# A change to a kernel

A Trainium2 kernel in Tile for eight cores. Each change is traced through the code before it is run; then its result is given, and at the end why.

## The inputs

From the reference program:

~~~python
kernel_name = 'mk_adaln_ffn_d1_seqx_r4_720240'
~~~

The reference program's inputs, by name, type and shape, before any split over the cores:

~~~text
x: bfloat16 [8, 256, 512]
cond_2048: bfloat16 [8, 512]
L0_cond_Wq: bfloat16 [256, 256]
L0_cond_Wk: bfloat16 [256, 256]
L0_cond_Wv: bfloat16 [256, 256]
L0_cond_b: bfloat16 [1]
L0_ffn_w1: bfloat16 [2048, 512]
L0_ffn_b1: bfloat16 [2048]
L0_ffn_ln_g: bfloat16 [2048]
L0_ffn_ln_b: bfloat16 [2048]
L0_ffn_w2: bfloat16 [512, 2048]
L0_ffn_b2: bfloat16 [512]
~~~

## The kernel

This version passes the check below.

~~~python
import contextlib
from concourse import bass, mybir
from concourse.kernels.custom_comms.mesh import tile_mesh_allgather_device
AF = mybir.ActivationFunctionType
ALU = mybir.AluOpType
AX = mybir.AxisListType
BF = mybir.dt.bfloat16
F32 = mybir.dt.float32
F16 = mybir.dt.float16
I16 = mybir.dt.int16
ENG = mybir.EngineType
NCORE = 8
RG = [list(range(NCORE))]
C = 256
T = 512
INNER = 2048
EPS = 1e-5
QFLOOR = 1e-5 * (1e-5 ** 0.5)
F16_MAGIC = 1536.0
NG = 4
R, J = 64, 2
W, D = INNER // J, T // J
def input_shard_spec():
    s = ("core_a", "core_b", "hbm")
    return {
        "x": (s, None, None),
        "cond_2048": (s, None),
        "L0_ffn_w1": (s, None),
        "L0_ffn_w2": (None, s),
    }
def kernel(tc, ins, outs):
    nc = tc.nc
    V, S, G, PE = nc.vector, nc.scalar, nc.gpsimd, nc.tensor
    out = outs[0]
    x, mask = ins["x"], ins["cond_2048"]
    with contextlib.ExitStack() as st:
        cp = st.enter_context(tc.sbuf_pool(name="const", bufs=1))
        wp = st.enter_context(tc.sbuf_pool(name="work", bufs=2))
        ps_s = st.enter_context(tc.psum_pool(name="ps_s", bufs=2))
        ps_av = st.enter_context(tc.psum_pool(name="ps_av", bufs=1))
        ps_m = st.enter_context(tc.psum_pool(name="ps_m", bufs=3))
        st.enter_context(tc.manual_schedule(engines={ENG.PE, ENG.Activation, ENG.DVE, ENG.Pool}))
        cache = {}
        def tile(name, shape, dt):
            if name not in cache:
                cache[name] = cp.tile(shape, dt, name=name)
            return cache[name]
        def misc(shape, dt, name):
            return ps_m.tile(shape, dt, name=name, tag="misc")
        wq = {n: tile("w_" + n, [128, 2, C], BF) for n in ("Wq", "Wk", "Wv")}
        xs = tile("xs", [128, 2, T], BF)
        w1s = tile("w1s", [128, 2, T], BF)
        w2s = tile("w2s", [128, 4, 256], BF)
        mrow = tile("mrow", [4, 128], BF)
        def load_w(e, n, ob):
            e.dma_start(out=wq[n][:, ob], in_=ins["L0_cond_" + n][ob * 128:(ob + 1) * 128, :])
        load_w(nc.sync, "Wq", 0)
        load_w(nc.scalar, "Wk", 0)
        for a in range(2):
            (nc.sync, nc.scalar)[a].dma_start(out=xs[:, a], in_=x[0, a * 128:(a + 1) * 128, :])
        nc.sync.dma_start(out=wq["Wv"][:], in_=ins["L0_cond_Wv"].rearrange("(a p) c -> p a c", p=128))
        nc.sync.dma_start(out=mrow[:], in_=mask.rearrange("o (a p) -> (o a) p", p=128))
        load_w(nc.scalar, "Wq", 1)
        load_w(nc.scalar, "Wk", 1)
        nc.sync.dma_start(out=w1s[:], in_=ins["L0_ffn_w1"].rearrange("(a p) t -> p a t", p=128))
        nc.sync.dma_start(out=w2s[:], in_=ins["L0_ffn_w2"].rearrange("(a p) t -> p a t", p=128))
        ident = tile("ident", [128, 128], BF)
        identf = tile("identf", [128, 128], F32)
        ident16 = tile("ident16", [128, 128], F16)
        ones = tile("ones", [128, 128], F32)
        warm = tile("warm", [128, T], BF)
        nhalf = tile("nhalf", [128, 1], F32)
        nmagic = tile("nmagic", [128, 1], F32)
        bsum = tile("bsum", [128, 128], F32)
        swap = tile("swap", [128, 128], F32)
        wTq = tile("wTq", [128, 2, C], BF)
        wTk = tile("wTk", [128, 2, C], BF)
        hmask = tile("hmask", [128, 8], F32)
        wTv = tile("wTv", [128, 2, C], BF)
        vaug = tile("vaug", [128, 4, 16, 32], BF)
        V.memset(warm[:], 0.0)
        G.memset(ones[:], 1.0)
        G.affine_select(identf[:], ones[:], pattern=[[-1, 128]], compare_op=ALU.is_equal,
                        fill=0.0, base=0, channel_multiplier=1)
        V.tensor_copy(ident[:], identf[:])
        V.tensor_reduce(hmask[:], identf[:].rearrange("p (h d) -> p h d", d=16), AX.X, ALU.add)
        G.memset(vaug[:].rearrange("p a b c -> p (a b c)"), 0.0)
        G.memset(nhalf[:], -0.5)
        G.memset(nmagic[:], -F16_MAGIC)
        G.tensor_copy(ident16[:], identf[:])
        bv = bsum[:].rearrange("p (j r) -> p j r", j=J)
        G.tensor_tensor(bv, identf[:, 0:R].unsqueeze(1).to_broadcast([128, J, R]),
                        identf[:, R:2 * R].unsqueeze(1).to_broadcast([128, J, R]), ALU.add)
        G.tensor_tensor(swap[:], bsum[:], identf[:], ALU.subtract)
        wps = ps_s.tile([128, 2, T], F32, name="sc", tag="sc")
        def warm_up(n):
            for i in range(n):
                PE.matmul(wps[:, 0], warm[:, :128], warm[:], start=True, stop=True)
        def w_transposed(n, ob, dst, evac):
            p = misc([128, 2, 128], BF, "wT_ps")
            for cb in range(2):
                PE.transpose(p[:, cb], wq[n][:, ob, cb * 128:(cb + 1) * 128], ident[:])
            evac(dst[:, :, ob * 128:(ob + 1) * 128], p[:])
        QT = tile("QT", [128, 2, T], BF)
        KT = tile("KT", [128, 2, T], BF)
        KZ = tile("KZ", [128, 16, T], BF)
        def proj(hg, w, dst):
            p = misc([128, T], F32, "pj_ps")
            for kc in range(2):
                PE.matmul(p[:], w[:, kc, hg * 128:(hg + 1) * 128], xs[:, kc], start=kc == 0, stop=kc == 1)
            return lambda evac: evac(dst[:, hg], p[:])
        def k_heads(E, *hs):
            for h in hs:
                E.tensor_scalar(KZ[:, h], KT[:, h // 8], hmask[:, h % 8:h % 8 + 1], None, ALU.mult)
        mcol = tile("mcol", [128, 4], F32)
        def mask_column():
            p = misc([128, 4], BF, "mcol_ps")
            PE.transpose(p[:], mrow[:], ident[:4, :4])
            V.tensor_copy(mcol[:], p[:])
            V.tensor_copy(vaug[:, :, :, 16:17], mcol[:].unsqueeze(2).unsqueeze(3).to_broadcast([128, 4, 16, 1]))
        def vproj(tt):
            p = misc([128, C], F32, "v_ps")
            for kc in range(2):
                PE.matmul(p[:], xs[:, kc, tt * 128:(tt + 1) * 128], wTv[:, kc], start=kc == 0, stop=kc == 1)
            V.tensor_scalar(vaug[:, tt, :, 0:16], p[:].rearrange("p (h d) -> p h d", d=16),
                            mcol[:, tt:tt + 1], None, ALU.mult)
        asum = tile("asum", [128, 2], F32)
        W1T = tile("W1T", [128, 8, 4, 256], BF)
        W2T = tile("W2T", [128, 8, 2, T], BF)
        wmean = tile("wmean", [128, 2], F32)
        wm127 = tile("wm127", [128, 2], F32)
        asums = tile("asums", [128, 8, 2], F32)
        thr = tile("thr", [128, 2], F32)
        nthr = tile("nthr", [128, 2], F32)
        def weight_sum(i, w):
            V.tensor_reduce(asum[:, i:i + 1], w[:].rearrange("p a b -> p (a b)"), AX.X, ALU.add,
                            apply_absolute_value=True)
        def weight_means():
            p = misc([128, 8, 2], F32, "as_ps")
            PE.matmul(p[:], ones[:], asums[:], start=True, stop=True)
            V.tensor_reduce(wmean[:], p[:].rearrange("p r f -> p f r"), AX.X, ALU.add)
            V.tensor_scalar(wmean[:], wmean[:], 1.0 / (INNER * T), 1e-5, ALU.mult, ALU.max)
            V.tensor_scalar(thr[:], wmean[:], 0.5, None, ALU.mult)
            V.tensor_scalar(nthr[:], wmean[:], -0.5, None, ALU.mult)
            V.tensor_scalar(wm127[:], wmean[:], 1.0 / 127.0, None, ALU.mult)
        def ternary(i, w):
            pos = wp.tile([128, 1024], BF, name="pos")
            neg = wp.tile([128, 1024], BF, name="neg")
            tern = tile(f"tern{i}", [128, 1024], BF)
            wf = w[:].rearrange("p a b -> p (a b)")
            V.tensor_scalar(pos[:], wf, thr[:, i:i + 1], None, ALU.is_gt)
            V.tensor_scalar(neg[:], wf, nthr[:, i:i + 1], None, ALU.is_lt)
            V.tensor_tensor(tern[:], pos[:], neg[:], ALU.subtract)
        def ternary_T(i, nb):
            p = misc([128, 1024], BF, "tern_ps")
            tv = cache[f"tern{i}"][:].rearrange("p (a b) -> p a b", a=nb)
            nk = 1024 // nb // 128
            pv = p[:].rearrange("p (k b) -> p k b", k=nk)
            for a in range(nb):
                for k in range(nk):
                    PE.transpose(pv[:, k, a * 128:(a + 1) * 128], tv[:, a, k * 128:(k + 1) * 128], ident[:])
            V.tensor_copy(tile(f"mine{i}", [128, 1024], BF)[:], p[:])
        def weights_exchange(i):
            dst = (W1T, W2T)[i]
            tile_mesh_allgather_device(tc, dst[:].rearrange("p r k c -> p r (k c)"), cache[f"mine{i}"][:],
                                       "R p f -> S p R f", replica_groups=RG)
        def late(out_ap, in_ap):
            nc.sync.dma_start(out=out_ap, in_=in_ap)
        b1 = tile("b1", [128, INNER], BF)
        lng = tile("lng", [128, W], BF)
        lnb = tile("lnb", [128, W], BF)
        xr = tile("xr", [128, NG, D], BF)
        br = tile("br", [128, D], BF)
        xb = tile("xb", [128, NG, D], F32)
        def late_loads():
            late(b1[:], ins["L0_ffn_b1"][:].unsqueeze(0).to_broadcast([128, INNER]))
            for t, n in ((lng, "L0_ffn_ln_g"), (lnb, "L0_ffn_ln_b")):
                for j in range(J):
                    late(t[j * R:(j + 1) * R, :], ins[n][j * W:(j + 1) * W].unsqueeze(0).to_broadcast([R, W]))
            for j in range(J):
                sl, dl = slice(j * R, (j + 1) * R), slice(j * D, (j + 1) * D)
                late(xr[sl], x[0].rearrange("(g r) t -> r g t", r=R)[:, :, dl])
                late(br[sl], ins["L0_ffn_b2"][dl].unsqueeze(0).to_broadcast([R, D]))
        def residual():
            G.tensor_tensor(xb[:], xr[:], br[:].unsqueeze(1).to_broadcast([128, NG, D]), ALU.add)
        steps = [(sg, kt, hp) for sg in range(4) for kt in range(4) for hp in range(2)]
        scs, avs, pts = {}, {}, {}
        def scores(n):
            if n >= len(steps):
                return
            sg, kt, hp = steps[n]
            scs[n] = ps_s.tile([128, 2, T], F32, name="sc", tag="sc")
            for hh in range(2):
                h = sg * 4 + hp * 2 + hh
                PE.matmul(scs[n][:, hh], KZ[:, h, kt * 128:(kt + 1) * 128], QT[:, h // 8, :], start=True, stop=True)
        def exp(n):
            pts[n] = wp.tile([128, 2, T], BF, name="pt", bufs=4)
            S.activation(pts[n][:], scs.pop(n)[:], AF.Exp, scale=0.25)
        def values(n):
            sg, kt, hp = steps[n]
            if (kt, hp) == (0, 0):
                avs[sg] = ps_av.tile([128, 4, 4, 32], F32, name="av", tag="av")
            pt = pts.pop(n)
            for hh in range(2):
                h = hp * 2 + hh
                for qt in range(4):
                    PE.matmul(avs[sg][:, qt, h, :], pt[:, hh, qt * 128:(qt + 1) * 128], vaug[:, kt, sg * 4 + h, :],
                              start=(kt == 0 and h == 0 and qt == 0), stop=kt == 3, skip_group_check=True)
        def col(g, name):
            return tile(f"{name}{g}", [128, 1], F32)[:]
        def normalize(g):
            p = avs[g]
            yT = tile(f"yT{g}", [128, 4, R], BF)
            rec = wp.tile([128, 4, 4, 1], F32, name="rec")
            V.reciprocal(rec[:], p[:, :, :, 16:17])
            V.tensor_tensor(yT[:].rearrange("p q (h d) -> p q h d", d=16), p[:, :, :, 0:16],
                            rec[:].to_broadcast([128, 4, 4, 16]), ALU.mult)
        def quant(qs, amax):
            V.tensor_scalar(qs, amax, QFLOOR, 1.0 / 127.0, ALU.max, ALU.mult)
            V.reciprocal(qs, qs)
        ycs = {}
        def rows(g):
            yc = misc([128, T], BF, "yc_ps")
            for qt in range(4):
                for j in range(J):
                    PE.transpose(yc[j * R:(j + 1) * R, qt * 128:(qt + 1) * 128], cache[f"yT{g}"][:, qt], ident[:])
            V.tensor_reduce(col(g, "am"), yc[:], AX.X, ALU.max, apply_absolute_value=True)
            quant(col(g, "qs"), col(g, "am"))
            ycs[g] = yc
        def rows_sq(g):
            S.activation(tile(f"ja{g}", [128, T], BF)[:], ycs[g][:], AF.Square, accum_out=col(g, "ssq"))
        def quantize(g):
            qb = misc([128, R], F32, "qb_ps")
            PE.matmul(qb[:], col(g, "qs")[:R].to_broadcast([R, 128]), identf[:R, :R], start=True, stop=True)
            yi = wp.tile([128, 4, R], I16, name="yi")
            V.tensor_tensor(yi[:], cache[f"yT{g}"][:], qb[:].unsqueeze(1).to_broadcast([128, 4, R]), ALU.mult)
            V.tensor_copy(tile(f"xq{g}", [128, 4, R], BF)[:], yi[:])
        def rsqrt(dst, msq, n):
            G.tensor_scalar(dst, msq, 1.0 / n, EPS, ALU.mult, ALU.add)
            G.tensor_tensor(dst, dst, nhalf[:], ALU.pow)
        def dequant(dq, amax, k):
            V.tensor_scalar(dq, dq, amax, 1e-5, ALU.mult, ALU.max)
            V.tensor_scalar(dq, dq, wm127[:, k:k + 1], None, ALU.mult)
        def scale1_pool(g):
            rsqrt(col(g, "dq"), col(g, "ssq"), T)
        def scale1(g):
            dequant(col(g, "dq"), col(g, "am"), 0)
            V.reciprocal(col(g, "rdq"), col(g, "dq"))
            V.tensor_scalar(tile(f"dg{g}", [128, R], BF)[:], ident[:, :R], col(g, "rdq"), None, ALU.mult)
            V.tensor_scalar(col(g, "hd"), col(g, "dq"), 0.5, None, ALU.mult)
        f1ps = {}
        def ffn1(g, c, ks, wide=False):
            if ks[0] == 0:
                if wide:
                    f1ps[g, c] = ps_s.tile([128, 512], F32, name="f1_ps", tag="sc")[:]
                else:
                    f1ps[g, c] = misc([128, 512], F32, "f1_ps")[:]
            p = f1ps[g, c]
            for k in ks:
                for j in range(J):
                    c0 = j * W + c * 512
                    if k < 4:
                        lhsT, rhs = cache[f"xq{g}"][:, k], W1T[:, c0 // 256:c0 // 256 + 2, k, :]
                    else:
                        lhsT, rhs = cache[f"dg{g}"][:], b1[:, c0:c0 + 512]
                    PE.matmul(p[j * R:(j + 1) * R], lhsT, rhs, start=k == 0, stop=k == 4)
        ths = {}
        def tanh(g, c):
            p = f1ps[g, c]
            th = wp.tile([128, 512], BF, name="th", bufs=3)
            S.activation(th[:], p, AF.Tanh, scale=col(g, "hd"))
            ths[g, c] = th
        def umul(g, c):
            V.scalar_tensor_tensor(tile(f"u{g}{c}", [128, 512], BF)[:], ths[g, c][:], 1.0, f1ps[g, c],
                                   ALU.add, ALU.mult)
        def gelu_table():
            S.activation(tile("gt", [128, 1], F32)[:], nhalf[:], AF.Gelu)
        def sums(g, c):
            return tile(f"sm{g}{c}", [128, 2], F32)[:]
        def gpart(g, c):
            return tile(f"g{g}{c}", [128, 512], BF)[:]
        def gelu(g, *cs):
            for c in cs or (0, 1):
                S.activation(gpart(g, c), cache[f"u{g}{c}"][:], AF.Gelu, scale=col(g, "hd"),
                             accum_out=sums(g, c)[:, 0:1])
        def gelu_sq(g, *cs):
            for c in cs or (0, 1):
                S.activation(tile(f"jb{g}", [128, W], BF)[:, :512], gpart(g, c), AF.Square,
                             accum_out=sums(g, c)[:, 1:2])
        def row_stats(g):
            for c in range(2):
                V.scalar_tensor_tensor(tile(f"jb{g}", [128, W], BF)[:, :512], gpart(g, c), 1.0, gpart(g, c),
                                       ALU.mult, ALU.mult, accum_out=sums(g, c)[:, 1:2])
        def ln_stats(g):
            p = misc([128, 2], F32, "xs_ps")
            for c in range(2):
                PE.matmul(p[:], bsum[:], sums(g, c), start=c == 0, stop=c == 1)
            nmu, e2, var = col(g, "nmu"), col(g, "e2"), col(g, "var")
            V.tensor_scalar(nmu, p[:, 0:1], -1.0 / INNER, None, ALU.mult)
            V.tensor_scalar(e2, p[:, 1:2], 1.0 / INNER, EPS, ALU.mult, ALU.add)
            V.scalar_tensor_tensor(var, nmu, nmu, e2, ALU.mult, ALU.subtract, reverse1=True)
            G.tensor_tensor(var, var, nhalf[:], ALU.pow)
        def ln_norm(g):
            hn = tile(f"hn{g}", [128, W], BF)
            for c in range(2):
                V.tensor_scalar(hn[:, c * 512:(c + 1) * 512], gpart(g, c), col(g, "nmu"), col(g, "var"),
                                ALU.add, ALU.mult)
        def ln_gain(g, E):
            E.tensor_tensor(cache[f"hn{g}"][:], cache[f"hn{g}"][:], lng[:], ALU.mult)
        def ln_bias(g, E):
            E.tensor_tensor(cache[f"hn{g}"][:], cache[f"hn{g}"][:], lnb[:], ALU.add)
        def absmax(g):
            V.tensor_reduce(col(g, "a2"), cache[f"hn{g}"][:], AX.X, ALU.max, apply_absolute_value=True)
        def amax(g):
            p = misc([128, 1], F32, "am_ps")
            PE.matmul(p[:], swap[:], col(g, "a2"), start=True, stop=True)
            V.tensor_scalar(col(g, "am2"), p[:], col(g, "a2"), None, ALU.max)
            quant(col(g, "q2"), col(g, "am2"))
        def hn_sq(g):
            S.activation(tile(f"jb{g}", [128, W], BF)[:], cache[f"hn{g}"][:], AF.Square, accum_out=col(g, "s2"))
        def scale2_pool(g):
            p = misc([128, 1], F32, "xs_ps")
            PE.matmul(p[:], bsum[:], col(g, "s2"), start=True, stop=True)
            V.tensor_scalar(col(g, "d2"), p[:], 1.0 / INNER, EPS, ALU.mult, ALU.add)
            G.tensor_tensor(col(g, "d2"), col(g, "d2"), nhalf[:], ALU.pow)
        def scale2(g):
            dequant(col(g, "d2"), col(g, "am2"), 1)
        NB = W // 128
        HB = NB // 2
        def hq(g):
            for c in range(2):
                V.tensor_scalar(tile(f"hq{g}{c}", [128, 512], F16)[:], cache[f"hn{g}"][:, c * 512:(c + 1) * 512],
                                col(g, "q2"), F16_MAGIC, ALU.mult, ALU.add)
        def busy(n):
            p = misc([128, 512], F32, "busy_ps")
            for i in range(n):
                PE.matmul(p[:], ident[:], xs[:, 0], start=True, stop=True)
        def hT(g, c, E, wide=False):
            if wide:
                p = ps_s.tile([128, HB, 128], F16, name="hT_ps", tag="sc")
            else:
                p = misc([128, HB, 128], F16, "hT_ps")
            for b in range(HB):
                PE.transpose(p[:, b], cache[f"hq{g}{c}"][:, b * 128:(b + 1) * 128], ident16[:])
            t = tile(f"hT{g}{c}", [128, HB, 128], BF)
            if E is V:
                V.tensor_scalar(t[:], p[:], -F16_MAGIC, None, ALU.add)
            else:
                S.activation(t[:], p[:], AF.Identity, bias=nmagic[:])
        f2ps = {}
        def ffn2(g, pool="sc", cs=(0, 1)):
            if 0 in cs:
                if pool == "sc":
                    f2ps[g] = ps_s.tile([128, D], F32, name="f2_ps", tag="sc")
                else:
                    f2ps[g] = ps_av.tile([128, D], F32, name="f2_ps", tag="av")
            p = f2ps[g]
            for c in cs:
                for b in range(HB):
                    for j in range(J):
                        it = j * NB + c * HB + b
                        for jj in range(J):
                            PE.matmul(p[jj * R:(jj + 1) * R], cache[f"hT{g}{c}"][:, b, j * R:(j + 1) * R],
                                      W2T[:, it // 2, it % 2, jj * D:(jj + 1) * D],
                                      start=(c, b, j) == (0, 0, 0), stop=(c, b, j) == (1, HB - 1, J - 1))
        def output(g):
            V.scalar_tensor_tensor(tile(f"o{g}", [128, D], BF)[:], f2ps[g][:], col(g, "d2"), xb[:, g],
                                   ALU.mult, ALU.add)
        oall = [tile(f"oall{g}", [128, 8, D], BF) for g in range(NG)]
        def send(cc, g):
            cc.remote_dma_broadcast_einops(oall[g][:], cache[f"o{g}"][:], remote_sem=cc.sems[g],
                                           repeat="R p f -> S p R f")
            cc.wait_inc(cc.sems[g], 16, acquire=[oall[g][:]])
            for j in range(J):
                (nc.sync, nc.scalar if g == 3 else nc.sync)[j].dma_start(
                    out=out[:, g * R:(g + 1) * R, j * D:(j + 1) * D].rearrange("b r d -> r b d"),
                    in_=oall[g][j * R:(j + 1) * R])
        warm_up(4)
        w_transposed("Wq", 0, wTq, V.tensor_copy)
        w_transposed("Wk", 0, wTk, S.copy)
        warm_up(2)
        eq = proj(0, wTq, QT)
        ek = proj(0, wTk, KT)
        eq(S.copy)
        ek(V.tensor_copy)
        k_heads(V, 0, 1)
        for ob in range(2):
            w_transposed("Wv", ob, wTv, V.tensor_copy)
        k_heads(V, 2, 3)
        k_heads(G, 4, 5, 6, 7)
        scores(0)
        scores(1)
        mask_column()
        vproj(0)
        weight_sum(0, w1s)
        vproj(1)
        weight_sum(1, w2s)
        tile_mesh_allgather_device(tc, asums[:], asum[:], "R p f -> S p R f", replica_groups=RG)
        def project(hg, w, dst):
            proj(hg, w, dst)(V.tensor_copy)
        pieces = []
        def run(f, *a):
            pieces.append((f, a))
            f(*a)
        L = lambda f, *a: (lambda: f(*a))
        P = lambda f, *a: (lambda: run(f, *a))
        def F(g, c, *ks):
            return P(ffn1, g, c, ks)
        plan = {
            0: [L(w_transposed, "Wq", 1, wTq, V.tensor_copy)],
            1: [L(vproj, 2), L(w_transposed, "Wk", 1, wTk, V.tensor_copy)],
            2: [L(vproj, 3), L(project, 1, wTq, QT)],
            3: [L(project, 1, wTk, KT), L(k_heads, G, 12, 13)],
            4: [weight_means, L(ternary, 0, w1s)],
            7: [L(k_heads, V, 8, 9)],
            8: [L(ternary_T, 0, 2), L(weights_exchange, 0)],
            9: [P(rows, 0)],
            10: [L(ternary, 1, w2s)],
            11: [P(rows_sq, 0), P(scale1_pool, 0), P(quantize, 0)],
            12: [L(k_heads, V, 10, 11), P(scale1, 0)],
            13: [L(ternary_T, 1, 4), L(weights_exchange, 1)],
            14: [F(0, 0, 0)],
            15: [F(0, 0, 1, 2), residual],
            16: [F(0, 0, 3), L(k_heads, V, 14, 15)],
            17: [F(0, 0, 4), P(rows, 1)],
            18: [P(tanh, 0, 0), P(umul, 0, 0), F(0, 1, 0, 1), P(quantize, 1)],
            19: [P(rows_sq, 1), P(scale1_pool, 1), F(0, 1, 2, 3)],
            20: [F(0, 1, 4), P(scale1, 1)],
            21: [F(1, 0, 0)],
            22: [P(tanh, 0, 1), P(umul, 0, 1), F(1, 0, 1, 2)],
            23: [F(1, 0, 3)],
            24: [F(1, 0, 4)],
            25: [P(tanh, 1, 0), P(umul, 1, 0), F(1, 1, 0, 1, 2), P(rows, 2)],
            26: [P(quantize, 2), F(1, 1, 3, 4)],
            27: [P(rows_sq, 2), P(scale1_pool, 2), P(tanh, 1, 1), P(umul, 1, 1), P(gelu, 0), P(gelu, 1),
                 F(2, 0, 0, 1, 2, 3), P(scale1, 2), F(2, 0, 4), F(2, 1, 0, 1, 2, 3, 4), P(gelu_sq, 1),
                 P(row_stats, 0), P(ln_stats, 0), P(ln_norm, 0), P(ln_gain, 0, V)],
            28: [P(tanh, 2, 0), P(ln_stats, 1), P(ln_bias, 0, G), P(ln_norm, 1), P(ln_gain, 1, V), P(umul, 2, 0)],
            29: [P(tanh, 2, 1), P(ln_bias, 1, G), P(umul, 2, 1)],
            30: [P(absmax, 0)],
            31: [],
        }
        late_loads()
        for n in range(32):
            exp(n)
            scores(n + 2)
            if n % 8 == 0 and n:
                normalize(n // 8 - 1)
            values(n)
            for piece in plan.get(n, ()):
                piece()
        normalize(3)
        gelu_table()
        run(amax, 0)
        run(hq, 0)
        run(rows, 3)
        run(rows_sq, 3)
        run(gelu, 2)
        run(gelu_sq, 2, 0)
        run(hT, 0, 0, V)
        run(scale1_pool, 3)
        run(quantize, 3)
        run(hT, 0, 1, V)
        run(scale1, 3)
        run(ffn1, 3, 0, (0, 1, 2, 3), True)
        run(absmax, 1)
        run(ffn1, 3, 0, (4,), True)
        run(ffn1, 3, 1, (0, 1, 2, 3, 4), True)
        run(tanh, 3, 0)
        run(umul, 3, 0)
        run(gelu_sq, 2, 1)
        run(tanh, 3, 1)
        run(gelu, 3, 0)
        run(gelu_sq, 3, 0)
        run(ln_stats, 2)
        run(umul, 3, 1)
        run(gelu, 3, 1)
        run(gelu_sq, 3, 1)
        run(ln_norm, 2)
        run(amax, 1)
        run(hq, 1)
        run(hT, 1, 0, S)
        run(hT, 1, 1, S)
        run(ln_gain, 2, V)
        run(ln_bias, 2, V)
        ffn2(0, "av")
        run(absmax, 2)
        hn_sq(0)
        ln_stats(3)
        amax(2)
        hq(2)
        ffn2(1)
        hn_sq(1)
        scale2_pool(0)
        ln_norm(3)
        hT(2, 0, S)
        scale2(0)
        output(0)
        hT(2, 1, S)
        ln_gain(3, V)
        ln_bias(3, V)
        absmax(3)
        hn_sq(3)
        scale2_pool(1)
        ffn2(2, "av", (0,))
        amax(3)
        hq(3)
        ffn2(2, "av", (1,))
        scale2_pool(3)
        hT(3, 0, V)
        hT(3, 1, S)
        scale2(1)
        output(1)
        hn_sq(2)
        with tc.collective(replica_groups=RG, shared_outs=[o[:] for o in oall], sems=NG) as cc:
            send(cc, 0)
            send(cc, 1)
            ffn2(3)
            scale2_pool(2)
            scale2(3)
            scale2(2)
            output(2)
            send(cc, 2)
            output(3)
            send(cc, 3)
~~~

## The check

Each version is built for the chip and then run in the instruction-level simulator with its race detector on. The run must end, and the outputs must be finite and agree with the reference within bounds. A version can fail by a data race, a semaphore race, a deadlock, NaN or inf, wrong values, a read of memory that it has not written, or a refusal by the build. The simulator fills memory that was never written with NaN and refuses most reads of bytes that still belong to an earlier tile. Tile gives a tile its slot at its first write; tiles of one tag take their slots in the order in which the code first writes them, while other ready work may be reordered; a deadlock over slots is found when the kernel is built. The race detector takes semaphore waits and drains, with what follows from them, as order. Queue order serves between TensorE's matmuls and transposes, except in the row-tile case below; on another engine it does not order a compute instruction's write after an earlier compute instruction's read, whatever the distance. It also counts as data races, when nothing orders them, two engines on one PSUM bank and 32-partition quadrant, reads included; two matmuls from different row tiles of one tiling mode into one bank and quadrant; and two Pool instructions in which different Q7 cores both read or both write the same 16 partitions, the cores being counted from each operand's start partition. A wait on an engine's compute instruction covers its earlier compute instructions. Most reads of SBUF or PSUM bytes last written under another tensor's name are refused, padding included.

## Change 1, to the kernel above

~~~diff
--- before.py
+++ after.py
@@ -70,6 +70,7 @@
         ones = tile("ones", [128, 128], F32)
         warm = tile("warm", [128, T], BF)
         nhalf = tile("nhalf", [128, 1], F32)
+        onesb = tile("onesb", [128, 1], BF)
         nmagic = tile("nmagic", [128, 1], F32)
         bsum = tile("bsum", [128, 128], F32)
         swap = tile("swap", [128, 128], F32)
@@ -86,6 +87,7 @@
         V.tensor_reduce(hmask[:], identf[:].rearrange("p (h d) -> p h d", d=16), AX.X, ALU.add)
         G.memset(vaug[:].rearrange("p a b c -> p (a b c)"), 0.0)
         G.memset(nhalf[:], -0.5)
+        G.memset(onesb[:], 1.0)
         G.memset(nmagic[:], -F16_MAGIC)
         G.tensor_copy(ident16[:], identf[:])
         bv = bsum[:].rearrange("p (j r) -> p j r", j=J)
@@ -160,10 +162,18 @@
                 for k in range(nk):
                     PE.transpose(pv[:, k, a * 128:(a + 1) * 128], tv[:, a, k * 128:(k + 1) * 128], ident[:])
             V.tensor_copy(tile(f"mine{i}", [128, 1024], BF)[:], p[:])
-        def weights_exchange(i):
-            dst = (W1T, W2T)[i]
-            tile_mesh_allgather_device(tc, dst[:].rearrange("p r k c -> p r (k c)"), cache[f"mine{i}"][:],
-                                       "R p f -> S p R f", replica_groups=RG)
+        oall = [tile(f"oall{g}", [128, 8, D], BF) for g in range(NG)]
+        exchange = contextlib.ExitStack()
+        ccs = []
+        def open_exchange():
+            shared = [W1T[:], W2T[:]] + [o[:] for o in oall]
+            ccs.append(exchange.enter_context(tc.collective(replica_groups=RG, shared_outs=shared, sems=2 + NG)))
+        def weights_send(i):
+            ccs[0].remote_dma_broadcast_einops((W1T, W2T)[i][:].rearrange("p r k c -> p r (k c)"),
+                                               cache[f"mine{i}"][:], remote_sem=ccs[0].sems[i],
+                                               repeat="R p f -> S p R f")
+        def weights_wait(i):
+            ccs[0].wait_inc(ccs[0].sems[i], 16, acquire=[(W1T, W2T)[i][:]])
         def late(out_ap, in_ap):
             nc.sync.dma_start(out=out_ap, in_=in_ap)
         b1 = tile("b1", [128, INNER], BF)
@@ -191,8 +201,13 @@
             sg, kt, hp = steps[n]
             scs[n] = ps_s.tile([128, 2, T], F32, name="sc", tag="sc")
             for hh in range(2):
-                h = sg * 4 + hp * 2 + hh
-                PE.matmul(scs[n][:, hh], KZ[:, h, kt * 128:(kt + 1) * 128], QT[:, h // 8, :], start=True, stop=True)
+                h = sg * 4 + hp + 2 * hh
+                if n == 0:
+                    PE.matmul(scs[n][:, hh], KT[h * 16:h * 16 + 16, 0, :128], QT[h * 16:h * 16 + 16, 0, :],
+                              start=True, stop=True)
+                else:
+                    PE.matmul(scs[n][:, hh], KZ[:, h, kt * 128:(kt + 1) * 128], QT[:, h // 8, :],
+                              start=True, stop=True)
         def exp(n):
             pts[n] = wp.tile([128, 2, T], BF, name="pt", bufs=4)
             S.activation(pts[n][:], scs.pop(n)[:], AF.Exp, scale=0.25)
@@ -202,7 +217,7 @@
                 avs[sg] = ps_av.tile([128, 4, 4, 32], F32, name="av", tag="av")
             pt = pts.pop(n)
             for hh in range(2):
-                h = hp * 2 + hh
+                h = hp + 2 * hh
                 for qt in range(4):
                     PE.matmul(avs[sg][:, qt, h, :], pt[:, hh, qt * 128:(qt + 1) * 128], vaug[:, kt, sg * 4 + h, :],
                               start=(kt == 0 and h == 0 and qt == 0), stop=kt == 3, skip_group_check=True)
@@ -227,22 +242,27 @@
             V.tensor_reduce(col(g, "am"), yc[:], AX.X, ALU.max, apply_absolute_value=True)
             quant(col(g, "qs"), col(g, "am"))
             ycs[g] = yc
-        def rows_sq(g):
-            S.activation(tile(f"ja{g}", [128, T], BF)[:], ycs[g][:], AF.Square, accum_out=col(g, "ssq"))
+        def squares(g):
+            yT = cache[f"yT{g}"]
+            G.tensor_tensor(tile(f"ysq{g}", [128, 4, R], BF)[:], yT[:], yT[:], ALU.mult)
+        qbs = {}
+        def row_sums(g):
+            p = qbs[g] = misc([128, R + 1], F32, "qb_ps")
+            for qt in range(4):
+                PE.matmul(p[:, R:], cache[f"ysq{g}"][:, qt].unsqueeze(1).to_broadcast([128, J, R]), onesb[:],
+                          start=qt == 0, stop=qt == 3)
         def quantize(g):
-            qb = misc([128, R], F32, "qb_ps")
-            PE.matmul(qb[:], col(g, "qs")[:R].to_broadcast([R, 128]), identf[:R, :R], start=True, stop=True)
+            row_sums(g)
+            qb = qbs[g]
+            PE.matmul(qb[:, :R], col(g, "qs")[:R].to_broadcast([R, 128]), identf[:R, :R], start=True, stop=True)
             yi = wp.tile([128, 4, R], I16, name="yi")
-            V.tensor_tensor(yi[:], cache[f"yT{g}"][:], qb[:].unsqueeze(1).to_broadcast([128, 4, R]), ALU.mult)
+            V.tensor_tensor(yi[:], cache[f"yT{g}"][:], qb[:, :R].unsqueeze(1).to_broadcast([128, 4, R]), ALU.mult)
+            V.tensor_scalar(col(g, "dq"), qb[:, R:], 1.0 / T, EPS, ALU.mult, ALU.add)
+            G.tensor_tensor(col(g, "dq"), col(g, "dq"), nhalf[:], ALU.pow)
             V.tensor_copy(tile(f"xq{g}", [128, 4, R], BF)[:], yi[:])
-        def rsqrt(dst, msq, n):
-            G.tensor_scalar(dst, msq, 1.0 / n, EPS, ALU.mult, ALU.add)
-            G.tensor_tensor(dst, dst, nhalf[:], ALU.pow)
         def dequant(dq, amax, k):
             V.tensor_scalar(dq, dq, amax, 1e-5, ALU.mult, ALU.max)
             V.tensor_scalar(dq, dq, wm127[:, k:k + 1], None, ALU.mult)
-        def scale1_pool(g):
-            rsqrt(col(g, "dq"), col(g, "ssq"), T)
         def scale1(g):
             dequant(col(g, "dq"), col(g, "am"), 0)
             V.reciprocal(col(g, "rdq"), col(g, "dq"))
@@ -366,11 +386,13 @@
         def output(g):
             V.scalar_tensor_tensor(tile(f"o{g}", [128, D], BF)[:], f2ps[g][:], col(g, "d2"), xb[:, g],
                                    ALU.mult, ALU.add)
-        oall = [tile(f"oall{g}", [128, 8, D], BF) for g in range(NG)]
-        def send(cc, g):
-            cc.remote_dma_broadcast_einops(oall[g][:], cache[f"o{g}"][:], remote_sem=cc.sems[g],
+        def send(g):
+            cc = ccs[0]
+            cc.remote_dma_broadcast_einops(oall[g][:], cache[f"o{g}"][:], remote_sem=cc.sems[2 + g],
                                            repeat="R p f -> S p R f")
-            cc.wait_inc(cc.sems[g], 16, acquire=[oall[g][:]])
+        def store(g):
+            cc = ccs[0]
+            cc.wait_inc(cc.sems[2 + g], 16, acquire=[oall[g][:]])
             for j in range(J):
                 (nc.sync, nc.scalar if g == 3 else nc.sync)[j].dma_start(
                     out=out[:, g * R:(g + 1) * R, j * D:(j + 1) * D].rearrange("b r d -> r b d"),
@@ -383,12 +405,14 @@
         ek = proj(0, wTk, KT)
         eq(S.copy)
         ek(V.tensor_copy)
-        k_heads(V, 0, 1)
+        w_transposed("Wq", 1, wTq, S.copy)
+        scores(0)
+        k_heads(V, 1, 3)
         for ob in range(2):
             w_transposed("Wv", ob, wTv, V.tensor_copy)
-        k_heads(V, 2, 3)
-        k_heads(G, 4, 5, 6, 7)
-        scores(0)
+        k_heads(V, 0, 2)
+        k_heads(G, 4, 6, 5, 7)
+        w_transposed("Wk", 1, wTk, S.copy)
         scores(1)
         mask_column()
         vproj(0)
@@ -407,37 +431,33 @@
         def F(g, c, *ks):
             return P(ffn1, g, c, ks)
         plan = {
-            0: [L(w_transposed, "Wq", 1, wTq, V.tensor_copy)],
-            1: [L(vproj, 2), L(w_transposed, "Wk", 1, wTk, V.tensor_copy)],
-            2: [L(vproj, 3), L(project, 1, wTq, QT)],
-            3: [L(project, 1, wTk, KT), L(k_heads, G, 12, 13)],
-            4: [weight_means, L(ternary, 0, w1s)],
-            7: [L(k_heads, V, 8, 9)],
-            8: [L(ternary_T, 0, 2), L(weights_exchange, 0)],
-            9: [P(rows, 0)],
-            10: [L(ternary, 1, w2s)],
-            11: [P(rows_sq, 0), P(scale1_pool, 0), P(quantize, 0)],
-            12: [L(k_heads, V, 10, 11), P(scale1, 0)],
-            13: [L(ternary_T, 1, 4), L(weights_exchange, 1)],
-            14: [F(0, 0, 0)],
-            15: [F(0, 0, 1, 2), residual],
-            16: [F(0, 0, 3), L(k_heads, V, 14, 15)],
-            17: [F(0, 0, 4), P(rows, 1)],
-            18: [P(tanh, 0, 0), P(umul, 0, 0), F(0, 1, 0, 1), P(quantize, 1)],
-            19: [P(rows_sq, 1), P(scale1_pool, 1), F(0, 1, 2, 3)],
-            20: [F(0, 1, 4), P(scale1, 1)],
-            21: [F(1, 0, 0)],
-            22: [P(tanh, 0, 1), P(umul, 0, 1), F(1, 0, 1, 2)],
-            23: [F(1, 0, 3)],
-            24: [F(1, 0, 4)],
-            25: [P(tanh, 1, 0), P(umul, 1, 0), F(1, 1, 0, 1, 2), P(rows, 2)],
-            26: [P(quantize, 2), F(1, 1, 3, 4)],
-            27: [P(rows_sq, 2), P(scale1_pool, 2), P(tanh, 1, 1), P(umul, 1, 1), P(gelu, 0), P(gelu, 1),
-                 F(2, 0, 0, 1, 2, 3), P(scale1, 2), F(2, 0, 4), F(2, 1, 0, 1, 2, 3, 4), P(gelu_sq, 1),
-                 P(row_stats, 0), P(ln_stats, 0), P(ln_norm, 0), P(ln_gain, 0, V)],
-            28: [P(tanh, 2, 0), P(ln_stats, 1), P(ln_bias, 0, G), P(ln_norm, 1), P(ln_gain, 1, V), P(umul, 2, 0)],
-            29: [P(tanh, 2, 1), P(ln_bias, 1, G), P(umul, 2, 1)],
-            30: [P(absmax, 0)],
+            1: [L(vproj, 2)],
+            2: [L(project, 1, wTq, QT), L(vproj, 3)],
+            3: [L(project, 1, wTk, KT), L(k_heads, G, 12, 14)],
+            5: [weight_means, L(ternary, 0, w1s), open_exchange],
+            7: [L(k_heads, V, 8, 10)],
+            8: [L(ternary_T, 0, 2), L(weights_send, 0), P(squares, 0), P(rows, 0)],
+            10: [P(quantize, 0), L(k_heads, V, 9, 11)],
+            12: [P(scale1, 0), L(ternary, 1, w2s), residual],
+            14: [L(weights_wait, 0), F(0, 0, 0, 1)],
+            15: [F(0, 0, 2, 3)],
+            16: [F(0, 0, 4), P(squares, 1)],
+            17: [P(tanh, 0, 0), P(umul, 0, 0), P(rows, 1)],
+            18: [F(0, 1, 0, 1), L(k_heads, V, 13, 15)],
+            19: [P(quantize, 1), F(0, 1, 2)],
+            20: [F(0, 1, 3, 4), L(ternary_T, 1, 4), L(weights_send, 1)],
+            21: [P(scale1, 1)],
+            22: [P(tanh, 0, 1), P(umul, 0, 1), F(1, 0, 0, 1)],
+            23: [F(1, 0, 2)],
+            24: [F(1, 0, 3, 4), P(squares, 2)],
+            25: [P(rows, 2)],
+            26: [P(tanh, 1, 0), P(umul, 1, 0), P(quantize, 2)],
+            27: [P(gelu, 0), F(1, 1, 0, 1, 2, 3, 4), P(gelu_sq, 0), P(scale1, 2), P(tanh, 1, 1), P(umul, 1, 1),
+                 F(2, 0, 0, 1, 2, 3, 4), P(gelu, 1), P(ln_stats, 0), F(2, 1, 0, 1, 2, 3, 4), P(gelu_sq, 1),
+                 P(tanh, 2, 0), P(tanh, 2, 1), P(busy, 4), P(ln_norm, 0),
+                 P(ln_gain, 0, V), P(ln_stats, 1), P(ln_bias, 0, G), P(umul, 2, 0), P(umul, 2, 1)],
+            28: [P(ln_norm, 1), P(ln_gain, 1, V), L(weights_wait, 1)],
+            29: [P(ln_bias, 1, G), P(absmax, 0)],
             31: [],
         }
         late_loads()
@@ -450,21 +470,19 @@
             for piece in plan.get(n, ()):
                 piece()
         normalize(3)
-        gelu_table()
+        run(gelu_table)
+        run(squares, 3)
         run(amax, 0)
         run(hq, 0)
         run(rows, 3)
-        run(rows_sq, 3)
         run(gelu, 2)
         run(gelu_sq, 2, 0)
         run(hT, 0, 0, V)
-        run(scale1_pool, 3)
         run(quantize, 3)
         run(hT, 0, 1, V)
         run(scale1, 3)
-        run(ffn1, 3, 0, (0, 1, 2, 3), True)
+        run(ffn1, 3, 0, (0, 1, 2, 3, 4), True)
         run(absmax, 1)
-        run(ffn1, 3, 0, (4,), True)
         run(ffn1, 3, 1, (0, 1, 2, 3, 4), True)
         run(tanh, 3, 0)
         run(umul, 3, 0)
@@ -479,47 +497,52 @@
         run(ln_norm, 2)
         run(amax, 1)
         run(hq, 1)
+        run(busy, 3)
+        run(ln_gain, 2, V)
+        run(ln_bias, 2, V)
+        run(ln_stats, 3)
         run(hT, 1, 0, S)
         run(hT, 1, 1, S)
-        run(ln_gain, 2, V)
-        run(ln_bias, 2, V)
         ffn2(0, "av")
-        run(absmax, 2)
         hn_sq(0)
-        ln_stats(3)
+        absmax(2)
+        ln_norm(3)
+        ln_gain(3, V)
         amax(2)
+        hn_sq(1)
+        ln_bias(3, V)
         hq(2)
+        hn_sq(2)
+        absmax(3)
         ffn2(1)
-        hn_sq(1)
         scale2_pool(0)
-        ln_norm(3)
         hT(2, 0, S)
+        hT(2, 1, S)
+        scale2_pool(1)
+        hn_sq(3)
         scale2(0)
         output(0)
-        hT(2, 1, S)
-        ln_gain(3, V)
-        ln_bias(3, V)
-        absmax(3)
-        hn_sq(3)
-        scale2_pool(1)
+        send(0)
         ffn2(2, "av", (0,))
         amax(3)
         hq(3)
+        scale2_pool(2)
         ffn2(2, "av", (1,))
-        scale2_pool(3)
+        scale2(1)
+        output(1)
+        send(1)
+        store(0)
         hT(3, 0, V)
         hT(3, 1, S)
-        scale2(1)
-        output(1)
-        hn_sq(2)
-        with tc.collective(replica_groups=RG, shared_outs=[o[:] for o in oall], sems=NG) as cc:
-            send(cc, 0)
-            send(cc, 1)
-            ffn2(3)
-            scale2_pool(2)
-            scale2(3)
-            scale2(2)
-            output(2)
-            send(cc, 2)
-            output(3)
-            send(cc, 3)
+        scale2_pool(3)
+        scale2(2)
+        output(2)
+        send(2)
+        store(1)
+        ffn2(3)
+        scale2(3)
+        output(3)
+        send(3)
+        store(2)
+        store(3)
+        exchange.close()
~~~

### Trace

1. The hunks, in order.
- `onesb` [128,1] BF is added, with a Pool memset.
- `weights_exchange` gives way to one long-lived collective: `open_exchange`, `weights_send`, `weights_wait`, six semaphores, and `oall` created earlier.
- `scores` and `values` change head order to `hp + 2*hh`. Step 0 reads `KT`/`QT` on 16 partitions instead of `KZ`.
- `rows_sq`, `rsqrt` and `scale1_pool` go; `squares` (Pool) and `row_sums` (PE) come. `qb` grows to [128,65] F32 in tag `misc`.
- `send` is split into `send` and `store`.
- The prologue, `plan` and tail are reordered; `busy` is now called.

2. Head order. For sg=0 the steps give n=0: h=0,2; n=1: h=1,3; n=2 (kt=1): h=0,2. `values` uses the same `h = hp + 2 * hh`, so each `pt[:, hh]` meets its own `vaug` head and `av` column. The `start` flag needs kt=0, h=0, qt=0, which is still the first matmul of the group (hp=0, hh=0). Later heads find cleared bits and overwrite. All four heads are covered.

3. Step 0 operands. `KT[h*16:h*16+16, 0, :128]` starts at partitions 0 and 32 for h=0 and 2, both legal row tile starts in the Trainium skill's TensorE page; QT uses the same partitions. `hmask` column h is one exactly on partitions 16h..16h+15, so a 16-row contraction equals the masked 128-row one. Do two row tiles meet in one bank? `scs[0]` is [128,2,512] F32, 4 KiB, so hh=0 and hh=1 fill separate 2 KiB banks. The old order would have asked for start 16; the new order avoids it. Neighbouring TensorE work writes `misc` banks or the other `sc` slot, so the two tiles share no bank.

4. KZ readiness. n=1 reads KZ 1,3, written by `k_heads(V, 1, 3)` before `scores(1)`. n=2, issued in trip 0, reads 0,2, written before the loop. n=8 and 9 (trips 6, 7) read 4,6 and 5,7 from Pool. n=16 (trip 14) reads 8,10 from plan 7, and n=17 reads 9,11 from plan 10. n=24 (trip 22) reads 12,14 from plan 3, and n=25 reads 13,15 from plan 18. The second halves of QT and KT come at plans 2 and 3 from `wTq`/`wTk` filled in the prologue, and `k_heads(G, 12, 14)` follows the KT projection. No head is read unwritten.

5. `squares` and `row_sums`. `ysq[p,qt,r]` is [128,4,64] BF; Pool reads and writes SBUF only. Its calls at plans 8, 16, 24 and after the loop follow `normalize` 0 to 3. The stationary operand broadcasts [128,2,64] to 128 columns and `onesb` moves one column, giving row j*64+r the sum over p; four qt trips give all 512 tokens. That is the former `ssq` with bf16-rounded squares, a small averaged error. The broadcast is a zero step in the free dimensions; dim 0 still steps one row.

6. Does the second `start=True` in `qb` destroy the sum? Column 64 has received its four adds, stop at qt=3. The next matmul writes columns 0..63 and clears bits over the bank, but the Trainium skill's PSUM page says bits only are cleared, data kept. Nothing accumulates into column 64 afterwards, so V reads the finished value. The K=128 and K=64 matmuls both start at row 0. Both readers of `qb` are V instructions after the matmuls, so there is no second reading engine.

7. `dq`: V writes mean plus EPS from PSUM, Pool raises to -0.5 in SBUF, and `scale1` multiplies it later. `scale1` is at 12, 21, 27 and the tail, after `quantize` at 10, 19, 26 and the tail. No call to a removed function remains: `scale2_pool` has its own pow.

8. `misc` slots, three. f1(0,0) lives 14 to 17, f1(0,1) 18 to 22 with `qb1` and then `tern_ps` beside it, f1(1,0) 22 to 26 with `yc2` beside it. In plan 27, f1(1,1) opens and closes at `umul`, f1(2,0) opens, `xs` opens and closes, then f1(2,1) opens, then `busy_ps`, then `xs` for group 1.
Suspicion: would `busy_ps` wait on f1(2,0), whose `umul` comes later? With strict rotation it would. But the old plan had f1(2,0), f1(2,1), `xs`, `xs` before `umul(2,0)` and built, and slots come from a free pool. Two live tiles leave one slot turning over: `xs` is released by V reads, `busy_ps` by its own matmuls. This does not stall. `yc` is now freed by V at once, easing the pressure.

9. Other tags. `th` (3) holds at most two. The two wide f1(3,·) take `sc` after the last exp and end at `umul`. `f2(0)` takes `av` after `normalize(3)`; `f2(2)` takes it after `output(0)`, which precedes it in code. `ffn2(1)` and `ffn2(3)` use `sc`. The build finds no slot cycle here.

10. Data order in plan 27 and the tail. `ln_stats(0)` needs both `sums` columns: `gelu(0)` and `gelu_sq(0)` precede it. For group 1, `gelu_sq(1)` precedes `ln_stats(1)`. For group 3, moved earlier, `gelu_sq(3,1)` already ran. `tanh(2,·)` reads `hd2` from `scale1(2)` earlier in 27. `absmax(0)` follows the Pool bias. `hn_sq(2)` and `hn_sq(3)` follow their `ln_bias`; `scale2_pool` for each group follows its `hn_sq`; `hq(3)` follows `amax(3)`; each `output` follows its `scale2`. All close.

11. The exchange. `weights_send(0)` reads `mine0`, written just before by `ternary_T`. The destination view is [128,8,1024], from a [128,1024] source, the same form as the output send. `weights_wait(0)` waits 16 on semaphore 0 and acquires W1T before the first `ffn1` at 14. `weights_send(1)` is at 20, the wait on semaphore 1 at 28, and the first W2T read is `ffn2(0)` after the loop. Outputs use semaphores 2 to 5, one per transfer, each waited once for 16, so no wait is met by another transfer's increment. The Trainium skill warns against sharing a semaphore among DMAs in flight; none is shared.

12. Is there a cross-core cycle? Every core sends W1 before waiting for it, W2 likewise, then send 0, send 1, store 0, send 2, store 1, send 3, store 2, store 3. Every wait follows that core's own matching send, and no send needs a later wait elsewhere. Shared buffers have no earlier user, so writes arriving after the opening at plan 5 destroy nothing. How the collective lowers its ready signals is not printed; work inside an open collective and several sends in one existed before. Each `store` reads `oall` after its acquire.

13. Space: four `ysq` of 512 B replace four `ja` of 1 KiB; `onesb` is tiny. SBUF use does not grow beyond that exchange.

14. Weighing. No ordering, slot or value fault was found. The riskiest new access is the 16-row score at partitions 0 and 32, closed by `scs[n][:, hh]` giving each row tile its own bank. Next come the broadcast stationary operand and the long-open collective, whose builder code is unseen. The forecast is that the version passes.

Verdict before the run: it passes the check (chance of passing: 82 in 100).

### Result

The version was refused by the build.

~~~text
AssertionError: matmul: the stationary operand (lhsT) lowers to [[256, 128], [0, 2], [1, 64]], which must be a [K, M] pattern with exactly one free dimension (got 3 dims including the partition dim); slice or rearrange lhsT so its free dims merge (the compiler back end: "RHS AP can only have one free dimension")
~~~

## Trying a fix

The message refuses a stationary operand whose pattern has two free dimensions, [0, 2] and [1, 64], after the partition pair [256, 128]. That is `ysq` in `row_sums`: a row is 4*64 = 256 elements, and `.unsqueeze(1).to_broadcast([128, J, R])` adds the zero step over J = 2 before the 64 columns. A zero step cannot merge with a unit step. `quantize` broadcasts `qs` along a single dimension, so it is not the same slip. A repair has to put the same 64 sums on both partition halves with a flat lhsT. One matmul per half, as `ffn1` already does, supplies this within `row_sums`; a doubled `ysq` would need more Pool work and more SBUF.

~~~diff
--- before.py
+++ after.py
@@ -250,6 +250,7 @@
             p = qbs[g] = misc([128, R + 1], F32, "qb_ps")
             for qt in range(4):
-                PE.matmul(p[:, R:], cache[f"ysq{g}"][:, qt].unsqueeze(1).to_broadcast([128, J, R]), onesb[:],
-                          start=qt == 0, stop=qt == 3)
+                for j in range(J):
+                    PE.matmul(p[j * R:(j + 1) * R, R:], cache[f"ysq{g}"][:, qt], onesb[:],
+                              start=qt == 0, stop=qt == 3)
         def quantize(g):
             row_sums(g)
~~~

Each lhsT is now [128, 64] with one free dimension. The two outputs start at partitions 0 and 64, in different quadrants, so one half's start does not clear the other's bits. All four token blocks are added before the `qs` matmul, which clears bits but keeps column 64. The new risk is small, since `ffn1` uses the same column halves. The greater risk is a fault in the exchange or the 16-row scores that the build had not reached. Chance of passing: 77 in 100.

The patched version passed the check.

The run confirms the cure: with a flat [128, 64] operand per half, the whole change builds and passes the check (not run on a chip). It gives up nothing of the change, and costs one more matmul per token block. A doubled `ysq` was not tried.

## Why change 1 failed

The deciding rule comes from the message: a stationary operand must be [K, M] with exactly one free dimension after lowering. Adjacent dimensions merge only when the outer step equals the inner run's extent, which would be 64 here. Before the change no stationary operand broke this: each was a flat slice or, for `qs`, a single column widened in place.

On a chip. The build refuses this version, so no program exists and nothing reaches a chip.

The trace in hindsight. Step 5 went wrong. It wrote "The broadcast is a zero step in the free dimensions; dim 0 still steps one row" and closed on that. The partition rule it tested is real, but it says nothing of how many free dimensions a stationary operand may have, which was never asked.

The printed kernel held the contrast. The other broadcast stationary operand, `col(g, "qs")[:R].to_broadcast([R, 128])`, keeps one free dimension. Before the change, matmul input patterns whose free dimensions do not merge appear only as moving ones, such as `W1T[:, c0 // 256:c0 // 256 + 2, k, :]`. The code also filled 128 output rows from 64-column operands with a `j` loop, in `rows` and `ffn1`. Step 14 named the operand as a risk and left its free dimensions unexamined.

Step 8 leaned in part on the old plan having built, but its conclusion held: the patched version differs only in `row_sums`, keeps the same plan, and passed.

To carry over. When a change puts a broadcast or multi-dimensional view in a matmul's stationary operand, write out its [step, count] pairs and check that the free dimensions merge into one; a zero step over a run of more than one element does not.
